# A change to a kernel

A Trainium2 kernel in raw Bass. Each change is traced through the code before it is run; then its result is given, and at the end why.

## The inputs

The reference program's inputs, by name, type and shape:

~~~text
x: float32 [128, 64, 128]
ctx_1024: float32 [128, 64, 128]
itok_BxS_0_4095: int32 [128, 64]
itok_BxS_0_511: int32 [128, 64]
L0_xattn_Wq: float32 [128, 128]
L0_xattn_bq: float32 [128]
L0_xattn_Wk: float32 [128, 128]
L0_xattn_bk: float32 [128]
L0_xattn_Wv: float32 [128, 128]
L0_xattn_bv: float32 [128]
L0_xattn_Wo: float32 [128, 128]
L0_xattn_bo: float32 [128]
L0_ffn_w1: float32 [512, 128]
L0_ffn_b1: float32 [512]
L0_ffn_w2: float32 [128, 512]
L0_ffn_b2: float32 [128]
L1_xattn_Wq: float32 [128, 128]
L1_xattn_bq: float32 [128]
L1_xattn_Wk: float32 [128, 128]
L1_xattn_bk: float32 [128]
L1_xattn_Wv: float32 [128, 128]
L1_xattn_bv: float32 [128]
L1_xattn_Wo: float32 [128, 128]
L1_xattn_bo: float32 [128]
L1_ffn_sim_matrix: float32 [128, 16]
L1_ffn_gates: float32 [16]
L1_ffn_q_proj: float32 [16, 128, 128]
L1_ffn_k_proj: float32 [16, 128, 128]
L1_ffn_v_proj: float32 [16, 128, 128]
L1_ffn_o_proj: float32 [16, 128, 128]
L2_xattn_Wq: float32 [128, 128]
L2_xattn_Wkv: float32 [16, 128]
L2_xattn_Wc: float32 [128, 128]
L2_ffn_attn_nw: float32 [128]
L2_ffn_attn_nb: float32 [128]
L2_ffn_wg: float32 [128, 8]
L2_ffn_inter_w: float32 [8, 128, 512]
L2_ffn_inter_b: float32 [8, 512]
L2_ffn_output_w: float32 [8, 512, 128]
L2_ffn_output_b: float32 [8, 128]
L2_ffn_res_inter_w: float32 [128, 512]
L2_ffn_res_inter_b: float32 [512]
L2_ffn_res_output_w: float32 [512, 128]
L2_ffn_res_output_b: float32 [128]
L2_ffn_res_coef: float32 [128, 2]
L3_xattn_kv_pos_ids: int32 [64]
L3_xattn_Wq: float32 [128, 128]
L3_xattn_Wkv: float32 [128, 256]
L3_xattn_Wo: float32 [128, 128]
L3_ffn_W_in: float32 [128, 512]
L3_ffn_b_in: float32 [512]
L3_ffn_W_out: float32 [512, 128]
L3_ffn_b_out: float32 [128]
~~~

## The kernel

This version passes the check below. Parts that the changes do not touch are left out, as marked.

~~~python
from contextlib import ExitStack
from collections import namedtuple
import concourse.bass as bass
import numpy as np
from concourse import mybir
ALU = mybir.AluOpType
ACT = mybir.ActivationFunctionType
AX_X = mybir.AxisListType.X
F32 = mybir.dt.float32
BF16 = mybir.dt.bfloat16
I32 = mybir.dt.int32
P = 128
D = 128
S = 64
H = 16
HD = D // H
TG = 4
GT = TG * P
SG = GT // S
LANES = 2
INV = 5
BANK = 512
# ... lines 23 to 31 left out
OneHot = namedtuple("OneHot", "top index hot")
class Chain:
    def __init__(self, eng, sem, i=None, per=0):
        self.eng, self.sem, self.i, self.per, self.n = eng, sem, i, per, 0
# ... lines 36 to 39 left out
    def wait(self, n=None):
        n = self.n if n is None else n
        self.eng.wait_ge(self.sem, n if self.i is None else self.per * self.i + n)
    def close(self):
        assert self.i is None or self.per == self.n, f"a round has {self.n} steps, not {self.per}"
def wait(eng, sem, value):
    if not isinstance(value, int) or value > 0:
        eng.wait_ge(sem, value)
def settle(eng, k):
    eng.sem_inc(k.settled, 1)
def pipeline(eng, count, parts, unroll=2, behind=2):
# ... lines 51 to 54 left out
        for lag, part in parts:
# ... lines 56 to 69 left out
def upto(value, most):
    return min(value, most) if isinstance(value, int) else value
# ... lines 72 to 86 left out
def layernorm(dve, k, h, g):
    for j in range(TG):
        t = TG * g + j
        last = dve.tensor_scalar(h[:, j, :], k.x[:, t, :], k.mv[:, t, 0:1], k.rstd[:, bass.ds(t, 1)],
                                 ALU.subtract, ALU.mult)
    return last
# ... lines 93 to 103 left out
        last = dve.bn_aggr(k.mvn[:, u, j, :], k.bn6[:, u, j, :])
# ... lines 105 to 123 left out
    chain = Chain(dve, s.stats_chain, g, tiles)
# ... lines 125 to 129 left out
        last = dve.bn_aggr(k.mvn[:, par, j, :], k.bn6[:, par, j, :])
# ... lines 131 to 147 left out
def four_transposes(pe, k, out, src):
    for j in range(TG):
        last = pe.transpose(out[:, P * j:P * j + P], src[:, j, :], k.ident[:, :])
    return last
# ... lines 152 to 158 left out
        block = ctx.enter_context(nc.Block())
        @block.sync
        def _(sp):
            x = k.dram["x"].rearrange("(t p) c -> p t c", p=P)
            for n in range(PIECES):
                sp.dma_start(k.x[:, TP * n:TP * n + TP, :], x[:, TP * n:TP * n + TP, :]).then_inc(loaded[n], 16)
            sp.dma_start(k.consts[:, :], k.dram["consts"]).then_inc(s.consts, 16)
        @block.gpsimd
        def _(pool):
            pool.memset(k.pad[:, :], 0.0).then_inc(k.started, 1)
# ... lines 169 to 190 left out
        def sb(name, shape, dt=F32):
            return ctx.enter_context(nc.sbuf_tensor(f"l0a_{name}", shape, dt))
# ... lines 193 to 197 left out
        ctxT = sb("ctxT", [P, LANES, GT])
        h = sb("h", [P, LANES, TG, D])
        hT = sb("hT", [P, LANES, GT])
# ... lines 201 to 209 left out
        ps = k.psum
        block = ctx.enter_context(nc.Block())
# ... lines 212 to 275 left out
        def _(pool):
            new_x_pool(pool, k, s, k.NG)
# ... lines 278 to 356 left out
def phase_l0_ffn(nc, k):
    d = k.dram
    FC = F0 // P
    with ExitStack() as ctx:
        def sb(name, shape, dt=F32):
            return ctx.enter_context(nc.sbuf_tensor(f"l0f_{name}", shape, dt))
# ... lines 363 to 376 left out
        qT = sb("qT", [P, 2, GT], BF16)
# ... lines 378 to 381 left out
        half = sb("half", [P, TG])
        zero_cols = 2048
        zero = sb("zero", [P, zero_cols])
        ps = k.psum
        psb = [p.bitcast(BF16) for p in ps]
        block = ctx.enter_context(nc.Block())
# ... lines 388 to 533 left out
def attention_core(nc, k, name, r, softmax_scale, wo_name, mask=None, bo=None):
    assert k.NT % TG == 0
    with ExitStack() as ctx:
        def sb(n, shape, dt=F32):
            return ctx.enter_context(nc.sbuf_tensor(f"{name}_{n}", shape, dt))
        s = sems(nc, ctx, name, "biased xn_ready stats_chain stats_ready mv_copied weights cleared q_ready v_ready score_psum max_ready "
                 "centred exp_ready pT_psum pT_ready o_psum rec_ready o_ready y_psum")
        wo = sb("wo", [P, D])
        orow = sb("orow", [P, D])
        kbd = sb("kbd", [P, 2, 2, 4, S])
        qT = sb("qT", [P, 2, P])
        vbd = sb("vbd", [P, 2, 2, H // 2, 32])
        top = sb("top", [P, 16])
# ... lines 547 to 550 left out
        ps = k.psum
        block = ctx.enter_context(nc.Block())
        scores = k.banks[:, 0:4, 0:4 * S].rearrange("p a (b n) -> p a b n", n=S)
        oT_psum, sum_psum = ps[6][:, 0:P], ps[6][:, P:2 * P]
        y_psum = ps[7].rearrange("p (t c) -> p t c", c=D)
        @block.sync
        def _(sp):
            sp.dma_start(wo[:, :], k.dram[wo_name]).then_inc(s.weights, 16)
            sp.dma_start(orow[:, :], k.dram[bo or "zero_row"]).then_inc(s.weights, 16)
# ... lines 560 to 590 left out
            def copy_mv(t, j):
                if j == TG - 1:
                    pool.wait_ge(s.stats_ready, t + 1)
                    settle(pool, k)
                    pool.tensor_copy(k.mv[:, bass.ds(t - TG + 1, TG), :], k.mvn[:, 0]).then_inc(s.mv_copied, TG)
            pipeline(pool, k.NT, [(5, copy_mv), (2, add_bias), (0, prepare), (2, prepare_v)], unroll=TG)
        @block.tensor
        def _(pe):
# ... lines 599 to 615 left out
            def turn(t, j):
# ... lines 617 to 623 left out
            def weigh(t, j):
# ... lines 625 to 632 left out
                for b in range(2):
                    for a in range(4):
                        for e in range(2):
                            last = pe.matmul(oT_psum[32 * a:32 * a + 32, S * b:S * b + S], vbd[:, par, b, 2 * a + e, :],
                                             pT[:, par, 2 * a + e, S * b:S * b + S], start=(e == 0), stop=(e == 1),
                                             skip_group_check=True)
                last.then_inc(s.o_psum, 1)
            def project(t, j):
                pe.wait_ge(s.o_ready, t + 1)
                if j == 0:
                    wait(pe, s.xn_ready, t)
                pe.matmul(y_psum[:, j, :], oT[:, j % 2], wo[:, :], start=True, stop=True).then_inc(s.y_psum, 1)
            pipeline(pe, k.NT, [(1, score), (2, turn), (4, project), (3, weigh)], unroll=TG)
        @block.scalar
        def _(act):
            def copy_pT(t, j):
                act.wait_ge(s.pT_psum, t + 1)
                wait(act, s.o_psum, t - 1)
                act.copy(pT[:, j % 2].rearrange("p a n -> p (a n)"), k.banks[:, 4:6, :].rearrange("p a n -> p (a n)")).then_inc(s.pT_ready, 1)
            def exp(t, j):
                act.wait_ge(s.centred, t + 1)
                all_heads = prob[:, j % 2].rearrange("p a n -> p (a n)")
                act.activation(all_heads, all_heads, ACT.Exp, scale=softmax_scale).then_inc(s.exp_ready, 1)
            pipeline(act, k.NT, [(2, copy_pT), (1, exp)], unroll=TG)
        @block.vector
        def _(dve):
            dve.wait_ge(s.weights, 16 * 2)
            def centre(t, j):
                par = j % 2
                dve.wait_ge(s.score_psum, t + 1)
                dve.tensor_reduce(top[:, :].rearrange("p (a b) -> p a b", a=4), scores, AX_X, ALU.max).then_inc(s.max_ready, 1)
# ... lines 664 to 668 left out
            def normalise(t, j):
                par = j % 2
                dve.wait_ge(s.o_psum, t + 1)
# ... lines 672 to 674 left out
                dve.tensor_tensor(oT[:, par], oT_psum, rec[:, :], ALU.mult).then_inc(s.o_ready, 1)
            def new_x(t, j):
# ... lines 677 to 696 left out
def residents(nc, k, ctx, name, segments=None):
    return Residents(
        qT=ctx.enter_context(nc.sbuf_tensor(f"{name}_qT", [P, k.NT * P], F32)),
        kT=ctx.enter_context(nc.sbuf_tensor(f"{name}_kT", [P, k.NT * P], F32)),
        v2=ctx.enter_context(nc.sbuf_tensor(f"{name}_v2", [P, 2 * k.NT, D // 2], F32)),
        segments=segments and ctx.enter_context(nc.sbuf_tensor(f"{name}_segments", [P, k.NT], F32)))
def store_v2(dve, k, r, g):
    for p in range(2):
        half = slice(64 * p, 64 * p + 64)
        out = r.v2[half, bass.ds(SG * g, SG), :].rearrange("k q (j n) -> k q j n", n=HD)
        psum = k.banks[half, 6:8, :].rearrange("k b (q j n) -> k (b q) j n", j=HD, n=2 * HD)[:, :, :, HD * p:HD * p + HD]
        last = dve.tensor_scalar(out, psum, 0.0, None, ALU.add)
    return last
CORE_SEMS = ("weights x_read biased xn_ready stats_chain stats_ready mv_copied q_ready k_ready v_ready score_psum max_ready "
# ... lines 711 to 724 stand in the diff
        self.rec = sb("rec", [P, P])
        self.oT = sb("oT", [P, 2, P])
        ps = k.psum
        self.score_banks = (ps[0], ps[1])
        self.scores = k.banks[:, 0:2, :].rearrange("p a (h n) -> p (a h) n", n=S)
        self.pT_banks = (ps[2], ps[3])
        self.oT_psum, self.sum_psum = ps[4][:, 0:P], ps[4][:, P:2 * P]
        self.y_psum = ps[5].rearrange("p (t c) -> p t c", c=D)
    def clear_v(self, pool, done):
        pool.memset(self.vbd[:, :, :, :, :].rearrange("p a b c d -> p (a b c d)"), 0.0).then_inc(done, 1)
    def score(self, pe, t, r, mask=None):
        s, j, u = self.s, r % TG, r // TG
        pe.wait_ge(s.q_ready, t - j + TG)
        pe.wait_ge(s.k_ready, t - j + TG)
        wait(pe, s.centred, t)
        if mask is not None:
            for a in range(2):
# ... lines 742 to 747 stand in the diff
                keys = slice(P * j + S * b, P * j + S * b + S)
                last = pe.matmul(self.score_banks[a][S * b:S * b + S, :], self.qT[rows, u, keys], self.kbd[rows, u, :, keys],
                                 start=mask is None, stop=True, skip_group_check=True)
        last.then_inc(s.score_psum, 1)
    def turn(self, pe, t, r):
        s = self.s
        pe.wait_ge(s.exp_ready, t + 1)
        wait(pe, s.pT_ready, t)
# ... lines 756 to 759 left out
    def weigh(self, pe, t, r):
        s, j, u = self.s, r % TG, r // TG
        pe.wait_ge(s.pT_ready, t + 1)
        pe.wait_ge(s.v_ready, t - j + TG)
        wait(pe, s.o_ready, t)
        for a in range(4):
            for e in range(2):
                pe.matmul(self.sum_psum[32 * a:32 * a + 32, :], self.k.pairsum[:, 32 * e:32 * e + 32], self.pT[:, r % 2, 2 * a + e, :],
                          start=(e == 0), stop=(e == 1), skip_group_check=True)
# ... lines 769 to 775 stand in the diff
    def project(self, pe, t, r):
        s, j = self.s, r % TG
        pe.wait_ge(s.o_ready, t + 1)
        if j == 0:
            wait(pe, s.xn_ready, t)
        pe.matmul(self.y_psum[:, j, :], self.oT[:, r % 2], self.wo[:, :], start=True, stop=True).then_inc(s.y_psum, 1)
    def exp(self, act, t, r):
        s = self.s
        act.wait_ge(s.centred, t + 1)
        all_heads = self.prob[:, r % 2].rearrange("p a n -> p (a n)")
        act.activation(all_heads, all_heads, ACT.Exp, scale=self.scale).then_inc(s.exp_ready, 1)
    def copy_pT(self, act, t, r):
        s = self.s
        act.wait_ge(s.pT_psum, t + 1)
        wait(act, s.o_psum, t - 1)
        act.copy(self.pT[:, r % 2].rearrange("p a n -> p (a n)"), self.k.banks[:, 2:4, :].rearrange("p a n -> p (a n)"))\
            .then_inc(s.pT_ready, 1)
    def centre(self, dve, t, r):
        s = self.s
        dve.wait_ge(s.score_psum, t + 1)
        dve.tensor_reduce(self.top[:, :], self.scores, AX_X, ALU.max).then_inc(s.max_ready, 1)
# ... lines 797 to 800 left out
    def normalise(self, dve, t, r):
        s = self.s
        dve.wait_ge(s.o_psum, t + 1)
# ... lines 804 to 806 left out
        dve.tensor_tensor(self.oT[:, r % 2], self.oT_psum, self.rec[:, :], ALU.mult).then_inc(s.o_ready, 1)
    def new_x(self, dve, t, r):
# ... lines 809 to 813 left out
        chain = Chain(dve, s.stats_chain, tile, 1)
# ... lines 815 to 835 left out
    def copy_mv(self, pool, t, r):
# ... lines 837 to 841 left out
    def v_slots(self, u, p):
        half = slice(64 * p, 64 * p + 64)
        return self.vbd[half, u].rearrange("k q (a e) (f n) -> k (q a) (e f) n", e=2, f=2)[:, :, 0:4:3, HD * p:HD * p + HD]
def phase_l1_attention(nc, k):
    with ExitStack() as ctx:
        def sb(name, shape, dt=F32):
            return ctx.enter_context(nc.sbuf_tensor(f"l1a_{name}", shape, dt))
        s = sems(nc, ctx, "l1a", CORE_SEMS + "var_ready std_ready rstd_ready bk_ready cleared ctx_loaded hT_psum hT_ready q_psum k_psum v_psum row_psum row_ready")
        orow = sb("orow", [P, D])
        core = AttentionCore(nc, k, ctx, s, "l1a", float(HD) ** -0.5, orow[:, :])
# ... lines 852 to 855 left out
        ctxT = sb("ctxT", [P, 2, GT])
        h = sb("h", [P, TG, D])
        hT = sb("hT", [P, GT])
        hq_bank, k_bank = k.psum[6], k.psum[7]
        WEIGHTS = 16 * 8
        block = ctx.enter_context(nc.Block())
# ... lines 862 to 869 left out
            def load(g, u):
                wait(sp, s.v_psum, TG * (g - 1))
                wait(sp, s.ctx_loaded, 16 * g)
                sp.dma_start(ctxT[:, u, :], k.dram["ctxT"][:, bass.ds(g * GT, GT)]).then_inc(s.ctx_loaded, 16)
            pipeline(sp, k.NG, [(0, load)])
        @block.gpsimd
        def _(pool):
            core.clear_v(pool, s.cleared)
            pool.wait_ge(s.row_ready, 1)
            pipeline(pool, k.NT, [(8, lambda t, r: core.copy_mv(pool, t, r)), (1, lambda t, r: core.add_bias(pool, t, r))],
                     unroll=RING, behind=8)
# ... lines 881 to 964 left out
    shape = [P, z.shape[1], z.shape[2]]
# ... lines 966 to 971 left out
def weave(eng, count, deepest, step, unroll=2, behind=2):
# ... lines 973 to 984 left out
def phase_l1_ffn(nc, k):
    E = 16
# ... lines 987 to 989 left out
    with ExitStack() as ctx:
        def sb(name, shape, dt=F32):
            return ctx.enter_context(nc.sbuf_tensor(f"l1f_{name}", shape, dt))
# ... lines 993 to 1002 left out
        hT = sb("hT", [P, 2, GT])
# ... lines 1004 to 1011 left out
        qT = sb("qT", [P, GT])
        kT = sb("kT", [P, GT])
# ... lines 1014 to 1020 left out
        ps = k.psum
        h_bank, att_bank, rw_bank, y_bank, q_bank, k_bank, v_bank, out_bank = ps
        block = ctx.enter_context(nc.Block())
# ... lines 1024 to 1041 left out
        def _(pool):
            pipeline(pool, k.NG, [(2, lambda g, m: xb_pool(pool, k, s, g, m)),
                                  (3, lambda g, m: x_copy_pool(pool, k, s, g, m))])
# ... lines 1045 to 1050 left out
            def turn(g):
                pe.wait_ge(s.h_ready, g + 1)
                wait(pe, s.rw_ready, g)
                four_transposes(pe, k, h_bank, h).then_inc(s.hT_psum, 1)
# ... lines 1055 to 1130 left out
            def copy_hT(g, m):
                act.wait_ge(s.hT_psum, g + 1)
                wait(act, s.xe_ready, E * (g - 1))
                act.copy(hT[:, m, :], h_bank).then_inc(s.hT_ready, 1)
# ... lines 1135 to 1149 left out
            def exp(g):
                act.wait_ge(s.c_ready, g + 1)
                act.activation(prob[:, :, :], prob[:, :, :], ACT.Exp, scale=float(D) ** -0.5).then_inc(s.exp_ready, 1)
            def copy_pT(g):
                act.wait_ge(s.pT_psum, g + 1)
                act.copy(pT[:, :, :].rearrange("p t n -> p (t n)"), att_bank).then_inc(s.pT_ready, 1)
# ... lines 1156 to 1181 left out
        def _(dve):
# ... lines 1183 to 1201 left out
            def norm(g):
                wait(dve, s.hT_psum, g)
                layernorm(dve, k, h, g).then_inc(s.h_ready, 1)
            def gate(g, chain, part):
# ... lines 1206 to 1227 left out
                elif part == 5:
# ... lines 1229 to 1233 left out
                    dve.tensor_tensor(rw[:, :, 0:E], shifted, wide(rec), ALU.mult).then_inc(s.rw_ready, 1)
                    chain.close()
            def weigh_x(g, m, e):
                if e % EC == 0:
                    dve.wait_ge(rwb_loaded[e // EC], 16 * (g + 1))
                if e == 0:
                    dve.wait_ge(s.hT_ready, g + 1)
                wait(dve, s.qkv_psum, E * g + e - NB + 1)
                dve.tensor_tensor(xe[:, e % NB, :], hT[:, m, :], rwb[:, m, e, :], ALU.mult).then_inc(s.xe_ready, 1)
# ... lines 1243 to 1247 left out
            def centre(g):
                dve.wait_ge(s.score_psum, g + 1)
                sc = att_bank.rearrange("p (t n) -> p t n", n=P)
                dve.tensor_reduce(c1[:, 0, :], sc, AX_X, ALU.max).then_inc(s.c_chain, 1)
# ... lines 1252 to 1255 left out
            def normalise(g):
                dve.wait_ge(s.exp_ready, g + 1)
                dve.tensor_reduce(c1[:, 1, :], prob[:, :, :], AX_X, ALU.add).then_inc(s.c_chain, 1)
# ... lines 1259 to 1263 left out
            def new_x(g, m):
                dve.wait_ge(s.yt_psum, g + 1)
                def add(xn):
                    dve.tensor_tensor(xn, k.xb[:, m], y_bank.rearrange("p (t c) -> p t c", c=D), ALU.add).then_inc(s.xn_ready, 1)
                x_update_dve(dve, k, s, g, m, add)
            def step(n, m, live):
                chain = Chain(dve, s.g_chain, n, 24)
                for e in range(E):
# ... lines 1272 to 1275 left out
                    if e == 5 and live(3):
                        new_x(n - 3, m(3))
                    if e == 7 and live(2):
                        centre(n - 2)
                    if e == 9 and live(2):
                        normalise(n - 2)
                    if 8 <= e <= 13 and live(0):
                        gate(n, chain, e - 8)
                if live(2):
# ... lines 1285 to 1416 stand in the diff
TWO_PI_LOW = 2 * np.pi - 6.28125
def l3_projections(nc, k, r):
    NP = k.NT + 1
    with ExitStack() as ctx:
        def sb(name, shape, dt=F32):
            return ctx.enter_context(nc.sbuf_tensor(f"l3p_{name}", shape, dt))
        s = sems(nc, ctx, "l3p", "var_ready std_ready rstd_ready weights t_chain angles_ready trig_ready table_ready ctx_loaded "
                 "h_ready hT_psum hT_ready q_psum q_chain q_roped qT_psum q_stored k_psum k_chain k_roped kT_psum k_stored v_psum v_stored")
        wq = sb("wq", [P, 2 * D])
# ... lines 1426 to 1433 left out
        ctxT = sb("ctxT", [P, 2, GT])
        ctx2 = sb("ctx2", [P, 2, SG, 2, S])
        h = sb("h", [P, TG, D])
        hT = sb("hT", [P, 2, GT])
        part = sb("part", [P, TG, D])
        qr = sb("qr", [P, TG, D])
        kr = sb("kr", [P, TG, D])
        ps = k.psum
        block = ctx.enter_context(nc.Block())
        @block.sync
        def _(sp):
            for dst, name in ((wq, "L3_xattn_Wq2"), (wk, "L3_xattn_Wk2"), (wv, "L3_xattn_Wv"), (posi, "positions"), (segi, "segments")):
                sp.dma_start(dst[:, :], k.dram[name]).then_inc(s.weights, 16)
            def load(g, m):
                wait(sp, s.v_psum, g - 1)
                wait(sp, s.ctx_loaded, 48 * g)
                group = k.dram["ctxT"][:, bass.ds(g * GT, GT)]
                sp.dma_start(ctxT[:, m, :], group).then_inc(s.ctx_loaded, 16)
                for copy in range(2):
                    sp.dma_start(ctx2[:, m, :, copy, :], group.rearrange("c (q n) -> c q n", n=S)).then_inc(s.ctx_loaded, 16)
            pipeline(sp, k.NG, [(0, load)])
        @block.tensor
        def _(pe):
            pe.wait_ge(s.weights, 16 * 5)
            def turn(g, m):
                pe.wait_ge(s.h_ready, g + 1)
                wait(pe, s.hT_ready, g)
                wait(pe, s.q_stored, g - 2)
                four_transposes(pe, k, ps[0], h).then_inc(s.hT_psum, 1)
# ... lines 1463 to 1467 left out
            def project(g, m):
                pe.wait_ge(s.ctx_loaded, 48 * (g + 1))
                wait(pe, s.k_roped, g)
                both(4, ctxT[:, m], wk).then_inc(s.k_psum, 1)
# ... lines 1472 to 1489 left out
        def _(act):
# ... lines 1491 to 1494 left out
            def copy_hT(g, m):
                act.wait_ge(s.hT_psum, g + 1)
                wait(act, s.q_psum, g - 1)
                act.copy(hT[:, m, :], ps[0]).then_inc(s.hT_ready, 1)
            def store_k(g, m):
                act.wait_ge(s.kT_psum, g + 1)
                settle(act, k)
                act.copy(r.kT[:, bass.ds(GT * g, GT)], ps[1]).then_inc(s.k_stored, 1)
            def store_q(g, m):
                act.wait_ge(s.qT_psum, g + 1)
                settle(act, k)
                act.copy(r.qT[:, bass.ds(GT * g, GT)], ps[0]).then_inc(s.q_stored, 1)
# ... lines 1507 to 1534 left out
            def norm(g, m):
                wait(dve, s.hT_psum, g)
                layernorm(dve, k, h, g).then_inc(s.h_ready, 1)
# ... lines 1538 to 1563 left out
            def store_v(g, m):
                dve.wait_ge(s.v_psum, g + 1)
                store_v2(dve, k, r, g).then_inc(s.v_stored, 1)
# ... lines 1567 to 1572 left out
        block = ctx.enter_context(nc.Block())
# ... lines 1574 to 1589 left out
        def copy(pool, t, par, used):
            wait(pool, used, t - 1)
            settle(pool, k)
            pool.tensor_copy(mask_b[:, par], masks[:, bass.ds(t, 1), :]).then_inc(ready, 1)
# ... lines 1594 to 1599 left out
def phase_l3_ffn(nc, k):
    FC = F0 // P
    with ExitStack() as ctx:
        def sb(name, shape, dt=F32):
            return ctx.enter_context(nc.sbuf_tensor(f"l3f_{name}", shape, dt))
        w = namedtuple("L3Ffn", "in_T win wout scale b_in b_out most inv hidden")(
            in_T=sb("in_T", [P, FC, D]), win=sb("win", [P, FC, P], BF16), wout=sb("wout", [P, FC, D]),
            scale=sb("scale", [P, 4, FC]), b_in=sb("b_in", [P, FC]), b_out=sb("b_out", [P, D]),
# ... lines 1608 to 1619 left out
def l3_ffn_scales(nc, k, w):
    FC = F0 // P
# ... lines 1622 to 1624 left out
        top = ctx.enter_context(nc.sbuf_tensor("l3s_top", [P, 2], F32))
        block = ctx.enter_context(nc.Block())
        @block.sync
        def _(sp):
            for dst, name in ((w.in_T, "L3_ffn_W_inT"), (w.wout, "L3_ffn_W_out")):
                sp.dma_start(dst[:, :, :].rearrange("p a b -> p (a b)"), k.dram[name]).then_inc(s.weights, 16)
            for dst, name in ((w.b_in, "L3_ffn_b_in"), (w.b_out, "L3_ffn_b_out")):
                sp.dma_start(dst[:, :], k.dram[name]).then_inc(s.weights, 16)
        @block.tensor
        def _(pe):
            pe.wait_ge(s.win_ready, 1)
            for c in range(FC):
                last = pe.transpose(k.psum[0][:, P * c:P * c + P], w.in_T[:, c, :], k.ident)
            last.then_inc(s.win_psum, 1)
        @block.scalar
        def _(act):
            finish_stats_act(act, k, s)
            act.wait_ge(s.win_psum, 1)
            act.copy(w.win[:, :, :].rearrange("p a b -> p (a b)"), k.psum[0])
        @block.gpsimd
        def _(pool):
            most_of_all(pool, s, w, 0)
# ... lines 1647 to 1681 left out
def l3_ffn_up(nc, k, w):
    FC = F0 // P
    with ExitStack() as ctx:
        def sb(name, shape, dt=F32):
            return ctx.enter_context(nc.sbuf_tensor(f"l3u_{name}", shape, dt))
# ... lines 1687 to 1690 left out
        top = sb("top", [P, 2])
        ps = k.psum
        block = ctx.enter_context(nc.Block())
        @block.tensor
        def _(pe):
            def turn(g, m):
                pe.wait_ge(s.h_ready, g + 1)
                wait(pe, s.split_ready, g - 1)
                four_transposes(pe, k, ps[m], h[:, m]).then_inc(s.hT_psum, 1)
# ... lines 1700 to 1723 left out
        def _(pool):
            most_of_all(pool, s, w, 1)
# ... lines 1726 to 1753 left out
def l3_ffn_down(nc, k, w):
    FC = F0 // P
    with ExitStack() as ctx:
        def sb(name, shape, dt=F32):
            return ctx.enter_context(nc.sbuf_tensor(f"l3d_{name}", shape, dt))
        s = sems(nc, ctx, "l3d", "scale_chain f_chain f_ready y_psum xb_ready xn_ready stored")
        f = sb("f", [P, 2, FC, GT])
        ps = k.psum
        out = k.dram["out"].rearrange("(t p) c -> p t c", p=P)
        block = ctx.enter_context(nc.Block())
# ... lines 1764 to 1801 left out
EXPERTS = 8
def phase_l2_ffn(nc, k):
    FC = F0 // P
    with ExitStack() as ctx:
        def sb(name, shape, dt=F32):
            return ctx.enter_context(nc.sbuf_tensor(f"l2f_{name}", shape, dt))
# ... lines 1808 to 1816 left out
def l2_ffn_gate(nc, k, w):
    FC = F0 // P
    N = EXPERTS + 2
    RING4 = 4
    with ExitStack() as ctx:
        def sb(name, shape, dt=F32):
            return ctx.enter_context(nc.sbuf_tensor(f"l2g_{name}", shape, dt))
# ... lines 1824 to 1832 left out
        both = sb("both", [P, k.NT])
# ... lines 1834 to 1841 left out
        hot = sb("hot", [P, 2, TG + 1, EXPERTS], BF16)
# ... lines 1843 to 1851 left out
        block = ctx.enter_context(nc.Block())
# ... lines 1853 to 1873 left out
            def copy_mv(g, m):
                pool.wait_ge(s.stats_ready, g + 1)
                settle(pool, k)
                pool.tensor_copy(k.mv[:, bass.ds(TG * g, TG), :], k.mvn[:, m % 2]).then_inc(s.mv_copied, 1)
# ... lines 1878 to 1881 left out
        def _(pe):
            pe.wait_ge(s.weights, 16 * 7)
            pe.wait_ge(s.consts_ready, 2)
            def turn(g, m):
                pe.wait_ge(s.h_ready, g + 1)
                wait(pe, s.aT_ready, g)
                four_transposes(pe, k, a_bank, h[:, m]).then_inc(s.aT_psum, 1)
# ... lines 1889 to 1907 left out
            def count(g, m):
# ... lines 1909 to 1912 left out
                E = EXPERTS
# ... lines 1914 to 1933 left out
            def exp(g, m):
                act.wait_ge(s.shift_ready, g + 1)
                act.activation(gates[:, m % 2].rearrange("p a b -> p (a b)"), gates[:, m % 2].rearrange("p a b -> p (a b)"), ACT.Exp)\
                    .then_inc(s.gate_exp, 1)
# ... lines 1938 to 1945 left out
        def _(dve):
# ... lines 1947 to 1974 left out
            def shift(g, m):
                chain = Chain(dve, s.g_chain, g, 12)
                G = gates[:, m % 2]
# ... lines 1978 to 1986 left out
            def gate(g, m):
# ... lines 1988 to 1990 left out
                G = gates[:, m % 2]
# ... lines 1992 to 2054 left out
def l2_ffn_experts(nc, k, w):
    FC = F0 // P
    C = min(GT, w.cap)
    CT = C // P
    per = w.cap // C
    with ExitStack() as ctx:
        def sb(name, shape, dt=F32):
            return ctx.enter_context(nc.sbuf_tensor(f"l2e_{name}", shape, dt))
# ... lines 2063 to 2067 left out
        rows = sb("rows", [P, 2, CT, D])
# ... lines 2069 to 2071 left out
        ps = k.psum
        items = EXPERTS * per
        block = ctx.enter_context(nc.Block())
# ... lines 2075 to 2078 left out
        def _(sp):
            def load(n, m):
                wait(sp, s.rT_psum, n - 1)
                wait(sp, s.rows_loaded, 16 * n)
                sp.dma_start(rows[:, m % 2], w.sent[bass.ds(C * n, C), :].rearrange("(t p) c -> p t c", p=P)).then_inc(s.rows_loaded, 16)
            pipeline(sp, items, [(0, load)], unroll=2 * per)
# ... lines 2085 to 2149 left out
        rows = ctx.enter_context(nc.sbuf_tensor("l2h_rows", [P, k.NT, D], F32))
        bn6 = ctx.enter_context(nc.sbuf_tensor("l2h_bn6", [P, k.NT, 6], F32))
        block = ctx.enter_context(nc.Block())
# ... lines 2153 to 2203 left out
    return np.concatenate([np.asarray(a, np.float32) for a in constant_parts().values()], axis=1)
def constant_columns():
    at, columns = 0, {}
# ... lines 2207 to 2210 left out
def build_program(nc, dram, tokens):
    NT = tokens // P
    with ExitStack() as ctx:
        k = Core()
        k.dram, k.NT, k.NG = dram, NT, NT // TG
        k.x = ctx.enter_context(nc.sbuf_tensor("x", [P, NT, D], F32))
        k.mv = ctx.enter_context(nc.sbuf_tensor("mean_var", [P, NT, 2], F32))
        k.rstd = ctx.enter_context(nc.sbuf_tensor("rstd", [P, NT], F32))
# ... lines 2219 to 2226 left out
        k.consts = ctx.enter_context(nc.sbuf_tensor("consts", [P, dram["consts"].shape[1]], F32))
        k.identb = ctx.enter_context(nc.sbuf_tensor("identb", [P, P], BF16))
        k.twinb = ctx.enter_context(nc.sbuf_tensor("twinb", [P, P], BF16))
        k.same2b = ctx.enter_context(nc.sbuf_tensor("same2b", [P, GT], BF16))
# ... lines 2231 to 2241 left out
        k.before = constant("before")
        k.token = constant("token")
        k.count16 = constant("count16")
        k.count128 = constant("count128")
# ... lines 2246 to 2250 left out
        k.headmask8 = constant("headmask8")
        k.twin = constant("twin")
        k.pairsum = constant("pairsum")
        k.banks = ctx.enter_context(nc.psum_tensor("banks", [P, 8, BANK], F32))
        k.psum = [k.banks[:, b, :] for b in range(8)]
# ... lines 2256 to 2266 left out
def kernel(**inputs):
# ... lines 2268 to 2274 left out
    lay = {"x": a["x"].reshape(tokens, D), "ctxT": a["ctx_1024"].reshape(tokens, D).T, "consts": constants()}
    for n in ("L0_xattn_Wq", "L0_xattn_Wk", "L0_xattn_Wv", "L0_xattn_Wo"):
        lay[n] = a[n]
    def rows(v):
# ... lines 2279 to 2290 left out
    lay["positions"] = _np.concatenate([pos, _np.tile(a["L3_xattn_kv_pos_ids"], 2)[:, None]], axis=1)
# ... lines 2292 to 2299 left out
    lay["L2_ffn_res_output_w"] = a["L2_ffn_res_output_w"].reshape(F0 // P, P, D).transpose(1, 0, 2).reshape(P, F0)
    lay["L2_ffn_res_output_b_x4"] = _np.tile(a["L2_ffn_res_output_b"], TG)[None, :]
    lay["L2_ffn_attn_nw"] = a["L2_ffn_attn_nw"][:, None]
    lay["L2_ffn_attn_nb"] = a["L2_ffn_attn_nb"][:, None]
    lay["L2_ffn_expert_sets"] = _np.concatenate([
        a["L2_ffn_inter_w"].reshape(8, P, F0),
        a["L2_ffn_output_w"].reshape(8, F0 // P, P, D).transpose(0, 2, 1, 3).reshape(8, P, F0),
        a["L2_ffn_inter_b"].reshape(8, F0 // P, P).transpose(0, 2, 1),
        _np.broadcast_to(a["L2_ffn_output_b"][:, None, :], (8, P, D))], axis=2).reshape(8 * P, -1)
# ... lines 2309 to 2315 stand in the diff
    for n in "qkvo":
        lay[f"L1_xattn_W{n}T"] = a[f"L1_xattn_W{n}"].T
    for n in "qk":
        lay[f"L1_xattn_b{n}"] = a[f"L1_xattn_b{n}"][:, None]
    lay["L1_xattn_bv"] = a["L1_xattn_bv"][:, None]
    lay["L1_xattn_bo"] = rows(a["L1_xattn_bo"])
    lay["L0_ffn_w1T"] = a["L0_ffn_w1"].T
    lay["L0_ffn_w2T"] = a["L0_ffn_w2"].T.reshape(F0 // P, P, D).transpose(1, 0, 2).reshape(P, F0)
    lay["L0_ffn_b1"] = rows(a["L0_ffn_b1"])
    lay["L0_ffn_b2"] = rows(a["L0_ffn_b2"])
    for n in ("L0_xattn_bq", "L0_xattn_bk", "L0_xattn_bo"):
        lay[n + "_x4"] = _np.tile(a[n], TG)[None, :]
# ... lines 2328 to 2337 left out
~~~

## The check

Each version is built for the chip and then run in the instruction-level simulator with its race detector on. The run must end, and the outputs must be finite and agree with the reference within bounds. A version can fail by a data race, a semaphore race, a deadlock, NaN or inf, wrong values, a read of memory that it has not written, or a refusal by the build. The simulator fills memory that was never written with NaN and refuses most reads of bytes that still belong to an earlier tile.

## Change 1, to the kernel above

~~~diff
--- before.py
+++ after.py
@@ -711,14 +711,14 @@
              "centred exp_ready pT_psum pT_ready o_psum rec_ready o_ready y_psum ")
 RING = 2 * TG
 class AttentionCore:
-    def __init__(self, nc, k, ctx, s, name, softmax_scale, bias=None):
+    def __init__(self, nc, k, ctx, s, name, softmax_scale, bias=None, v_pairs=H // 2):
         def sb(n, shape, dt=F32):
             return ctx.enter_context(nc.sbuf_tensor(f"{name}_{n}", shape, dt))
-        self.k, self.s, self.scale, self.bias = k, s, softmax_scale, bias
+        self.k, self.s, self.scale, self.bias, self.v_pairs = k, s, softmax_scale, bias, v_pairs
         self.wo = sb("wo", [P, D])
         self.qT = sb("qT", [P, 2, GT])
         self.kbd = sb("kbd", [P, 2, 8, GT])
-        self.vbd = sb("vbd", [P, 2, SG, H // 2, 32])
+        self.vbd = sb("vbd", [P, 2, SG, v_pairs, 32])
         self.top = sb("top", [P, H])
         self.prob = sb("prob", [P, 2, H, S])
         self.pT = sb("pT", [P, 2, 8, P])
@@ -742,6 +742,8 @@
                 rows = slice(64 * a, 64 * a + 64)
                 pe.matmul(self.score_banks[a], self.k.twinb[rows, :], mask[rows].unsqueeze(1).to_broadcast([64, 8, S]),
                           start=True, stop=False, skip_group_check=True)
+        else:
+            settle(pe, self.k)
         for a in range(2):
             rows = slice(64 * a, 64 * a + 64)
             for b in range(2):
@@ -769,7 +771,7 @@
         for b in range(2):
             for a in range(4):
                 for e in range(2):
-                    last = pe.matmul(self.oT_psum[32 * a:32 * a + 32, S * b:S * b + S], self.vbd[:, u, 2 * j + b, 2 * a + e, :],
+                    last = pe.matmul(self.oT_psum[32 * a:32 * a + 32, S * b:S * b + S], self.vbd[:, u, 2 * j + b, (2 * a + e) % self.v_pairs, :],
                                      self.pT[:, r % 2, 2 * a + e, S * b:S * b + S], start=(e == 0), stop=(e == 1),
                                      skip_group_check=True)
         last.then_inc(s.o_psum, 1)
@@ -1285,132 +1287,172 @@
                     for e in range(E):
                         weigh_ao(n - 2, m(2), e)
             weave(dve, k.NG, 3, step)
-def l2_projections(nc, k, r):
+def phase_l2_attention(nc, k):
     with ExitStack() as ctx:
         def sb(name, shape, dt=F32):
-            return ctx.enter_context(nc.sbuf_tensor(f"l2p_{name}", shape, dt))
-        s = sems(nc, ctx, "l2p", "var_ready std_ready rstd_ready weights ctx_loaded h_ready hT_psum hT_ready q_psum q_stored score_psum "
-                 "hot_chain hot_ready kvw_psum kvw_ready hotT_psum hotT_ready k_psum k_stored v_psum v_stored")
+            return ctx.enter_context(nc.sbuf_tensor(f"l2c_{name}", shape, dt))
+        s = sems(nc, ctx, "l2a", CORE_SEMS + "var_ready std_ready rstd_ready cleared shift_ready ctx_loaded h_ready hT_psum hT_ready "
+                 "q_psum q_copied choice_psum hot_chain hot_ready kvw_ready hotT_psum hotT_ready k_psum v_psum")
+        core = AttentionCore(nc, k, ctx, s, "l2a", float(HD) ** -0.5, v_pairs=2)
         wq = sb("wq", [P, D])
-        wkv = sb("wkv", [P, 2 * D])
-        ctxT = sb("ctxT", [P, 4, GT])
+        wkv = sb("wkv", [P, 2 * HD])
+        ctxT = sb("ctxT", [P, 2, GT])
+        shift = sb("shift", [P, k.NT])
         h = sb("h", [P, TG, D])
-        hT = sb("hT", [P, 2, GT])
+        hT = sb("hT", [P, GT])
         q = sb("q", [P, 2, GT])
-        kvw = sb("kvw", [P, 2, TG, 2 * D])
+        kw = sb("kw", [P, TG, H, HD])
+        vw = sb("vw", [P, TG, HD])
+        top = sb("top", [P, TG])
+        index = sb("index", [P, TG])
+        marks = sb("marks", [P, TG, S])
         hot = sb("hot", [P, TG, P])
-        top = sb("top", [P, 2, TG])
-        hotT = sb("hotT", [P, SG, 2, S])
-        ps = k.psum
+        hotT = sb("hotT", [P, GT])
+        q_bank, c_bank = k.psum[6], k.psum[7]
+        choice = c_bank[:, 0:TG * S].rearrange("p (t n) -> p t n", n=S)
+        kvw = c_bank[:, TG * S:TG * S + TG * 2 * HD].rearrange("p (t n) -> p t n", n=2 * HD)
+        WEIGHTS = 16 * 3
         block = ctx.enter_context(nc.Block())
+        def at_group(part):
+            return lambda t, r: part(t, r // TG) if r % TG == 0 else None
         @block.sync
         def _(sp):
-            sp.dma_start(wq[:, :], k.dram["L2_xattn_WqT"]).then_inc(s.weights, 16)
-            sp.dma_start(wkv[:, :], k.dram["L2_xattn_WkvT_heads"]).then_inc(s.weights, 16)
-            def load(g, m):
-                wait(sp, s.kvw_psum, g - 3)
+            for dst, name in ((wq, "L2_xattn_WqT"), (wkv, "L2_xattn_WkvT"), (core.wo, "L2_xattn_WcT")):
+                sp.dma_start(dst[:, :], k.dram[name]).then_inc(s.weights, 16)
+            def load(g, u):
+                wait(sp, s.kvw_ready, TG * (g - 1))
                 wait(sp, s.ctx_loaded, 16 * g)
-                sp.dma_start(ctxT[:, m, :], k.dram["ctxT"][:, bass.ds(g * GT, GT)]).then_inc(s.ctx_loaded, 16)
-            pipeline(sp, k.NG, [(1, load)], unroll=4, behind=4)
+                sp.dma_start(ctxT[:, u, :], k.dram["ctxT"][:, bass.ds(g * GT, GT)]).then_inc(s.ctx_loaded, 16)
+            pipeline(sp, k.NG, [(0, load)])
+        @block.gpsimd
+        def _(pool):
+            pool.memset(hot[:, :, :].rearrange("p t n -> p (t n)"), 0.0).then_inc(s.cleared, 1)
+            core.clear_v(pool, s.cleared)
+            def keep_q(at, u):
+                pool.wait_ge(s.q_copied, at + TG)
+                wait(pool, s.score_psum, at - TG)
+                pool.tensor_copy(core.qT[:, u, :], q[:, u, :]).then_inc(s.q_ready, TG)
+            pipeline(pool, k.NT, [(15, lambda t, r: core.copy_mv(pool, t, r)), (9, at_group(keep_q))], unroll=RING, behind=8)
         @block.tensor
         def _(pe):
-            pe.wait_ge(s.weights, 16 * 2)
-            def turn(g, m):
-                pe.wait_ge(s.h_ready, g + 1)
-                wait(pe, s.hT_ready, g)
-                four_transposes(pe, k, ps[0], h).then_inc(s.hT_psum, 1)
-            def keys(g, m):
-                pe.wait_ge(s.hotT_ready, g + 1)
-                pe.wait_ge(s.kvw_ready, g + 1)
-                pe.wait_ge(s.q_stored, upto(g + 3, k.NG))
-                wait(pe, s.k_stored, g)
-                for j in range(TG):
-                    last = pe.matmul(ps[1][:, P * j:P * j + P], kvw[:, m % 2, j, 0:D], hotT[:, 2 * j:2 * j + 2, 0, :],
+            pe.wait_ge(s.weights, WEIGHTS)
+            pe.wait_ge(s.cleared, 2)
+            def turn(at, u):
+                pe.wait_ge(s.h_ready, at + TG)
+                wait(pe, s.k_ready, at - TG)
+                four_transposes(pe, k, q_bank, h).then_inc(s.hT_psum, TG)
+            def queries(at, u):
+                pe.wait_ge(s.hT_ready, at + TG)
+                pe.matmul(q_bank, wq[:, :], hT[:, :], start=True, stop=True).then_inc(s.q_psum, TG)
+            def choose(at, u):
+                pe.wait_ge(s.q_copied, at + TG)
+                pe.wait_ge(s.ctx_loaded, 4 * at + 16)
+                wait(pe, s.v_ready, at)
+                for j in range(TG):
+                    pe.matmul(kvw[:, j, :], ctxT[:, u, P * j:P * j + P], wkv[:, :], start=True, stop=True)
+                for j in range(TG):
+                    for b in range(2):
+                        seq = slice(P * j + S * b, P * j + S * b + S)
+                        last = pe.matmul(choice[S * b:S * b + S, j, :], q[:, u, seq], ctxT[:, u, seq], start=True, stop=True)
+                last.then_inc(s.choice_psum, TG)
+            def turn_hot(at, u):
+                pe.wait_ge(s.hot_ready, at + TG)
+                pe.wait_ge(s.kvw_ready, at + TG)
+                four_transposes(pe, k, c_bank, hot).then_inc(s.hotT_psum, TG)
+            def values(at, u):
+                pe.wait_ge(s.hotT_ready, at + TG)
+                for b in range(SG):
+                    for p in range(2):
+                        last = pe.matmul(c_bank[64 * p:64 * p + 64, HD * b:HD * b + HD], hotT[:, S * b:S * b + S], vw[:, b // 2, :],
+                                         start=True, stop=True)
+                last.then_inc(s.v_psum, TG)
+            def keys(at, u):
+                pe.wait_ge(s.hotT_ready, at + TG)
+                pe.wait_ge(s.q_copied, upto(at + 2 * TG, k.NT))
+                for j in range(TG):
+                    last = pe.matmul(q_bank[:, P * j:P * j + P], kw[:, j].rearrange("p h n -> p (h n)"), hotT[:, P * j:P * j + P],
                                      start=True, stop=True)
-                last.then_inc(s.k_psum, 1)
-            def values(g, m):
-                wait(pe, s.v_stored, g)
-                for b in range(SG):
-                    last = pe.matmul(ps[6 + b // 4][:, D * (b % 4):D * (b % 4) + D], hotT[:, b], kvw[:, m % 2, b // 2, D:2 * D],
-                                     start=True, stop=True)
-                last.then_inc(s.v_psum, 1)
-            def queries(g, m):
-                pe.wait_ge(s.hT_ready, g + 1)
-                wait(pe, s.k_stored, g - 2)
-                wait(pe, s.q_stored, g)
-                pe.matmul(ps[1], wq[:, :], hT[:, m % 2, :], start=True, stop=True).then_inc(s.q_psum, 1)
-            def score(g, m):
-                pe.wait_ge(s.q_stored, g + 1)
-                pe.wait_ge(s.ctx_loaded, 16 * (g + 1))
-                wait(pe, s.hot_ready, g)
-                pe.matmul(ps[2], k.identb[:, :], k.same2b[:, :], start=True, stop=False, skip_group_check=True)
-                for j in range(TG):
-                    last = pe.matmul(ps[2][:, P * j:P * j + P], q[:, m % 2, P * j:P * j + P], ctxT[:, m, P * j:P * j + P],
-                                     start=False, stop=True, skip_group_check=True)
-                last.then_inc(s.score_psum, 1)
-            def project(g, m):
-                wait(pe, s.kvw_ready, g)
-                for j in range(TG):
-                    last = pe.matmul(ps[4 + j // 2][:, 2 * D * (j % 2):2 * D * (j % 2) + 2 * D], ctxT[:, m, P * j:P * j + P], wkv[:, :],
-                                     start=True, stop=True)
-                last.then_inc(s.kvw_psum, 1)
-            def turn_hot(g, m):
-                pe.wait_ge(s.hot_ready, g + 1)
-                wait(pe, s.hotT_ready, g)
-                four_transposes(pe, k, ps[3], hot).then_inc(s.hotT_psum, 1)
-            pipeline(pe, k.NG, [(0, turn), (4, keys), (4, values), (1, queries), (3, project), (2, score), (3, turn_hot)], unroll=4)
+                last.then_inc(s.k_psum, TG)
+            pipeline(pe, k.NT, [(11, lambda t, r: core.score(pe, t, r)), (12, lambda t, r: core.turn(pe, t, r)),
+                                (14, lambda t, r: core.project(pe, t, r)), (13, lambda t, r: core.weigh(pe, t, r)),
+                                (3, at_group(turn)), (4, at_group(queries)), (5, at_group(choose)), (7, at_group(turn_hot)),
+                                (8, at_group(values)), (9, at_group(keys))], unroll=RING, behind=8)
         @block.scalar
         def _(act):
             finish_stats_act(act, k, s)
-            def copy_hT(g, m):
-                act.wait_ge(s.hT_psum, g + 1)
-                wait(act, s.q_psum, g - 1)
-                act.copy(hT[:, m % 2, :], ps[0]).then_inc(s.hT_ready, 1)
-            def store_k(g, m):
-                act.wait_ge(s.k_psum, g + 1)
+            act.wait_ge(s.shift_ready, 1)
+            def norm(at, u):
+                wait(act, s.hT_psum, at)
                 settle(act, k)
-                act.copy(r.kT[:, bass.ds(GT * g, GT)], ps[1]).then_inc(s.k_stored, 1)
-            def store_q(g, m):
-                act.wait_ge(s.q_psum, g + 1)
-                wait(act, s.score_psum, g - 1)
-                settle(act, k)
-                act.copy(q[:, m % 2, :], ps[1])
-                act.copy(r.qT[:, bass.ds(GT * g, GT)], ps[1]).then_inc(s.q_stored, 1)
-            def copy_hotT(g, m):
-                act.wait_ge(s.hotT_psum, g + 1)
-                wait(act, s.v_psum, g)
-                for copy in range(2):
-                    last = act.copy(hotT[:, :, copy, :], ps[3].rearrange("p (b n) -> p b n", n=S))
-                last.then_inc(s.hotT_ready, 1)
-            pipeline(act, k.NG, [(0, copy_hT), (4, store_k), (1, store_q), (3, copy_hotT)], unroll=4)
+                for n in range(TG):
+                    last = act.activation(h[:, n, :], k.x[:, bass.ds(at + n, 1), :], ACT.Identity, bias=shift[:, bass.ds(at + n, 1)],
+                                          scale=k.rstd[:, bass.ds(at + n, 1)])
+                last.then_inc(s.h_ready, TG)
+            def copy_hT(at, u):
+                act.wait_ge(s.hT_psum, at + TG)
+                wait(act, s.q_psum, at)
+                act.copy(hT[:, :], q_bank).then_inc(s.hT_ready, TG)
+            def copy_q(at, u):
+                act.wait_ge(s.q_psum, at + TG)
+                wait(act, s.q_ready, at - TG)
+                wait(act, s.choice_psum, at - TG)
+                act.copy(q[:, u, :], q_bank).then_inc(s.q_copied, TG)
+            def copy_kvw(at, u):
+                act.wait_ge(s.choice_psum, at + TG)
+                wait(act, s.k_psum, at)
+                act.copy(vw[:, :, :], kvw[:, :, HD:2 * HD])
+                act.copy(kw[:, :, :, :], kvw[:, :, 0:HD].unsqueeze(2).to_broadcast([P, TG, H, HD])).then_inc(s.kvw_ready, TG)
+            def copy_hotT(at, u):
+                act.wait_ge(s.hotT_psum, at + TG)
+                wait(act, s.k_psum, at)
+                act.copy(hotT[:, :], c_bank).then_inc(s.hotT_ready, TG)
+            def spread_k(at, u, slots):
+                act.wait_ge(s.k_psum, at + TG)
+                wait(act, s.score_psum, at - TG)
+                for n in slots:
+                    last = act.activation(core.kbd[:, u, n, :], q_bank, ACT.Copy, scale=k.headmask8[:, n:n + 1])
+                return last
+            pipeline(act, k.NT, [(12, lambda t, r: core.copy_pT(act, t, r)), (11, lambda t, r: core.exp(act, t, r)),
+                                 (3, at_group(copy_hT)), (4, at_group(copy_q)), (5, at_group(copy_kvw)), (7, at_group(copy_hotT)),
+                                 (9, at_group(lambda at, u: spread_k(at, u, range(0, 4)))),
+                                 (10, at_group(lambda at, u: spread_k(at, u, range(4, 8)).then_inc(s.k_ready, TG))),
+                                 (0, at_group(norm))], unroll=RING, behind=8)
         @block.vector
         def _(dve):
             finish_stats_dve(dve, k, s)
-            def norm(g, m):
-                wait(dve, s.hT_psum, g)
-                layernorm(dve, k, h, g).then_inc(s.h_ready, 1)
-            def store_v(g, m):
-                dve.wait_ge(s.v_psum, g + 1)
-                store_v2(dve, k, r, g).then_inc(s.v_stored, 1)
-            def copy_kvw(g, m):
-                dve.wait_ge(s.kvw_psum, g + 1)
-                wait(dve, s.v_psum, g - 1)
-                dve.tensor_copy(kvw[:, m % 2].rearrange("p t n -> p (t n)"), k.banks[:, 4:6, :].rearrange("p b n -> p (b n)"))\
-                    .then_inc(s.kvw_ready, 1)
-            def choose(g, m):
-                chain = Chain(dve, s.hot_chain, g, 5)
-                dve.wait_ge(s.score_psum, g + 1)
-                wait(dve, s.hotT_psum, g)
-                first_max(dve, chain, ps[2].rearrange("p (t n) -> p t n", n=P), k.count128,
-                          OneHot(top=top[:, 0, :], index=top[:, 1, :], hot=hot[:, :, :]))
-                dve.sem_inc(s.hot_ready, 1)
-                chain.close()
-            pipeline(dve, k.NG, [(0, norm), (4, store_v), (3, copy_kvw), (2, choose)], unroll=4)
-def phase_l2_attention(nc, k):
-    with ExitStack() as ctx:
-        r = residents(nc, k, ctx, "l2")
-        l2_projections(nc, k, r)
-        attention_core(nc, k, "l2a", r, float(HD) ** -0.5, "L2_xattn_WcT")
+            dve.scalar_tensor_tensor(out=shift[:, :], in0=k.mv[:, :, 0], scalar=-1.0, in1=k.rstd[:, :], op0=ALU.mult, op1=ALU.mult)\
+                .then_inc(s.shift_ready, 1)
+            dve.wait_ge(s.cleared, 2)
+            def choose(at, u):
+                go = lambda ins: ins.then_inc(s.hot_chain, 1)
+                wide = lambda ap: ap.unsqueeze(2).to_broadcast([P, TG, S])
+                count = k.count128[:, S:P].unsqueeze(1).to_broadcast([P, TG, S])
+                dve.wait_ge(s.kvw_ready, at + TG)
+                go(dve.tensor_reduce(top[:, :], choice, AX_X, ALU.max))
+                dve.wait_ge(s.hot_chain, at + 1)
+                go(dve.tensor_tensor(marks[:, :, :], choice, wide(top[:, :]), ALU.is_equal))
+                dve.wait_ge(s.hot_chain, at + 2)
+                go(dve.tensor_tensor(marks[:, :, :], marks[:, :, :], count, ALU.mult))
+                dve.wait_ge(s.hot_chain, at + 3)
+                go(dve.tensor_reduce(index[:, :], marks[:, :, :], AX_X, ALU.min))
+                dve.wait_ge(s.hot_chain, at + 4)
+                wait(dve, s.hotT_psum, at)
+                for b in range(2):
+                    rows = slice(S * b, S * b + S)
+                    last = dve.tensor_tensor(hot[rows, :, rows], count[rows], wide(index[:, :])[rows], ALU.is_equal)
+                last.then_inc(s.hot_ready, TG)
+            def store_v(at, u):
+                dve.wait_ge(s.v_psum, at + TG)
+                wait(dve, s.o_psum, at - TG)
+                for p in range(2):
+                    half = slice(64 * p, 64 * p + 64)
+                    slots = core.vbd[half, u].rearrange("k q e (f n) -> k q (e f) n", f=2)[:, :, 0:4:3, HD * p:HD * p + HD]
+                    last = dve.tensor_copy(slots, c_bank[half, 0:SG * HD].rearrange("k (q n) -> k q n", n=HD).unsqueeze(2)
+                                           .to_broadcast([64, SG, 2, HD]))
+                last.then_inc(s.v_ready, TG)
+            pipeline(dve, k.NT, [(11, lambda t, r: core.centre(dve, t, r)), (13, lambda t, r: core.normalise(dve, t, r)),
+                                 (14, lambda t, r: core.new_x(dve, t, r)), (6, at_group(choose)), (8, at_group(store_v))],
+                     unroll=RING, behind=8)
 HALF = HD // 2
 LOOKBACK = 4
 TWO_PI_HIGH = 6.28125
@@ -2309,7 +2351,7 @@
     lay["L2_xattn_WqT"] = a["L2_xattn_Wq"].T
     lay["L2_xattn_WcT"] = a["L2_xattn_Wc"].T
     kv = a["L2_xattn_Wkv"].T
-    lay["L2_xattn_WkvT_heads"] = _np.concatenate([_np.tile(kv[:, :HD], H), _np.tile(kv[:, HD:], H)], axis=1)
+    lay["L2_xattn_WkvT"] = kv
     lay["L1_ffn_sim_matrix"] = a["L1_ffn_sim_matrix"]
     lay["L1_ffn_gates"] = rows(a["L1_ffn_gates"])
     lay["zero_row"] = _np.zeros((P, D), _np.float32)
~~~

### Trace

1. The diff, in order.
 - `AttentionCore.__init__` gains `v_pairs`, which sizes `vbd` as `[P, 2, SG, v_pairs, 32]`.
 - `score` gains `settle(pe, ...)` when there is no mask.
 - `weigh` indexes `vbd` with `(2 * a + e) % self.v_pairs`.
 - `l2_projections` with its `l2p` semaphores and residents goes, and so does the `attention_core` call. A fused `phase_l2_attention` replaces them, with core banks 0-5, `q_bank`=6, `c_bank`=7, new buffers `shift`, `kw`, `vw`, `index`, `marks`, and `hotT` in a new shape.
 - The host entry becomes `L2_xattn_WkvT`, `[128, 16]`.

2. `v_pairs`. With the default 8, 2a+e is at most 7, so the modulo changes nothing for other callers. With 2 the index is e. `store_v` splits 32 columns into f=2, n=16, merges (e f), takes 0:4:3, that is (e0,f0) and (e1,f1), at columns 8p..8p+7 of partition half p. That is the pattern of `v_slots`. There is one K/V head, so every a may use the same two slots. `clear_v` zeroes the rest, and DVE and PE both wait `s.cleared` at 2, which is the total of both pool memsets. Closed.

3. `settle` only increments `k.settled`; no printed line waits on it. `wkv` is `[P, 16]` and the host array is 128 by 16. PE waits `WEIGHTS` = 48 for three DMAs, `core.wo` included.

4. Who writes `shift`, and is `k.mv` safe? DVE computes mean·(-1)·rstd after `finish_stats_dve`. The end of that function is left out; the removed `layernorm` read the same `k.rstd` at the same place. ACT waits `shift_ready` 1 before `norm`. `copy_mv` later overwrites `k.mv`, but only after statistics that descend from `h_ready`, hence from `shift_ready`.

5. Lags of the group parts, at = 0, 4, 8. PE: `turn` trips 3, 7, 11; `queries` 4, 8, 12; `choose` 5, 9, 13; `turn_hot` 7, 11, 15; `values` 8, 12, 16; `keys` 9, 13, 17. Since unroll is 8, u = r//4 alternates 0, 1, matching SP's parity of g.

6. Bank 6, in PE order: turn(0), queries(0), turn(4), queries(4), keys(0), turn(8).
 - queries(0) waits `hT_ready` 4, so `copy_hT` has read.
 - turn(4) follows choose(0), which waited `q_copied` 4.
 - keys(0) waits `q_copied` at 8, so q(4) has left the bank.
 - turn(8) waits `k_ready` 4, given by the second half of `spread_k`; the ACT queue is FIFO, so slots 0-3 are read too.
 Can `upto(at + 2 * TG, k.NT)` with a symbolic `at` ask for more than NT? A steady trip below NT at lag 9 has a group start at most NT-12, giving NT-4. Drained trips would carry integers and be clipped.

7. Bank 7. choose(0) writes choice in columns 0-255 and kvw in 256-319. ACT waits `choice_psum` and copies; DVE waits `kvw_ready`, so the two readers never overlap. turn_hot(0) waits `hot_ready` 4 and `kvw_ready` 4. values(0) waits `hotT_ready`, so ACT has read the transposes. choose(4) waits `v_ready` 4, so `store_v` has read. Every output is a single start/stop matmul on its own columns or its own partition half, with no accumulation open; as the Trainium skill's PSUM page states, `first_mm` clears bits and not data. The kvw results survive the choice matmuls.

8. SBUF reuse.
 - h: `norm` at 4 waits `hT_psum` 4. hT: `copy_hT` waits `q_psum` at.
 - q[u]: copy_q(8) waits `q_ready` 4 and `choice_psum` 4, covering both readers of group 0.
 - qT and kbd[u]: group 8 waits `score_psum` 4, so scores of tiles 0-3 are over. vbd[u]: `o_psum` 4 likewise.
 - hotT, kw, vw: group 4 waits `k_psum` 4. PE issues values(0) before keys(0), and matmuls complete in program order per the TensorE page.
 - ctxT: load g=2 waits `kvw_ready` 4, after both uses. `choose` needs 4·at+16 = 16(g+1).
 - hot: DVE waits `hotT_psum` at before rewriting.

9. The chain on `hot_chain`: four increments per group, waits at+1 to at+4, with at = 4g. For group 4 these are 5, 6, 7, 8, following 4 left by group 0. Each DVE read-after-write of `top`, `marks`, `index` has its wait; overwriting `index` for group 4 follows `kvw_ready` 8, which follows PE's wait on `hot_ready` 4.

10. Values of the choice. `count128` is left out; its former use with 128 columns, and a product with equality followed by MIN, fit negative ascending numbers, so columns 64-127 are negative as well. The minimum is then the first maximum. `hot[rows, :, rows]` fills only the diagonal blocks; off-diagonal blocks stay zero from the memset. Transposed, keys gives channels by queries and values gives 64 queries on partitions 64p. The `same2b` mask is no longer needed, as each choice matmul only covers its own sequence.

11. Operands. `hot` inputs `count[rows]` and `index[rows]` both start at 0 or both at 64. PSUM reads use one PSUM input per DVE instruction. Pool only touches SBUF. Does `norm`'s input `[P, 1, D]` against an output `[P, D]` matter? The kept `tensor_copy(mask_b[:, par], masks[:, bass.ds(t, 1), :])` seems to take the same form on Pool; for `activation` no printed line decides, and element counts agree.

12. Deadlock. Trip 9: PE choose(4) needs store_v(0) of DVE trip 8 and q(4) of ACT trip 8; then keys(0). ACT trip 9 `copy_kvw(4)` needs both, then spreads. DVE choose(4) in trip 10. Trip 11: score(0) needs `q_ready` 4 (Pool trip 9) and `k_ready` 4 (ACT trip 10); centre(0), then exp(0). Trip 12: turn, `copy_pT`, values(4), store_v(4). Trip 13: weigh(0), then choose(8), whose `v_ready` 8 came in trip 12; keys(4) needs q(8) of ACT trip 12, whose `q_ready` 4 is old. Trip 14: project(0) stands before weigh(1) and needs normalise(0) of trip 13. keep_q(8) in Pool trip 17 needs `score_psum` 4 from trip 14. copy_mv for tile 3 in Pool trip 18 follows new_x in trip 17. Every wait points to an earlier trip or an earlier place in the same trip.

13. Tail: group NT-4 has `keys` waiting for `q_copied` NT, which its own `copy_q` supplies. The body of `pipeline` is left out; kept calls already use lags above `behind` (5 against 2). The negative-value concern is met by `behind=8`, at least as large as any subtraction used.

14. Space: `vbd` takes 4 KiB here against 32 KiB at eight pairs, and the residents go, so no sum is required. The riskiest new access is PE `keys` writing bank 6 between two other groups' uses; `pe.wait_ge(s.q_copied, upto(at + 2 * TG, k.NT))` and `turn`'s `k_ready` wait close it. What remains open is the unprinted helpers, the activation rank and a changed layernorm rounding, all minor. The forecast is a pass.

Verdict before the run: it passes the check (chance of passing: 77 in 100).

### Result

The version passed the check. It also gave the right result on a Trainium2 chip.

## Why change 1 passed

A near version failed with a data race:

~~~text
PsumBankConflict: PSUM bank conflict (core 0): Activation READ(banks) and the earlier DVE READ(banks) both use PSUM bank 7, partitions 0-31, and nothing orders them: the earlier instruction is DVE instruction #2994 and engine Activation is only synchronized with DVE instructions through #2993.
Prior Instruction I-11575 : DVE TensorReduce wait:S[l2a_choice_psum]>=4 out=[dt.float32@l2c_top_set:[[4, 128], [1, 4]]] in=[dt.float32@banks_set+3584:[[4096, 128], [64, 4], [1, 64]]] op=AluOpType.max axis=AxisListType.X  update:S[l2a_hot_chain]++1
[cut]
~~~

From that version to this one:

~~~diff
--- before.py
+++ after.py
@@ -1428,5 +1428,5 @@
                 wide = lambda ap: ap.unsqueeze(2).to_broadcast([P, TG, S])
                 count = k.count128[:, S:P].unsqueeze(1).to_broadcast([P, TG, S])
-                dve.wait_ge(s.choice_psum, at + TG)
+                dve.wait_ge(s.kvw_ready, at + TG)
                 go(dve.tensor_reduce(top[:, :], choice, AX_X, ALU.max))
                 dve.wait_ge(s.hot_chain, at + 1)
~~~

The place most easily broken is bank 7 after `choose` on PE. It holds `choice` in columns 0-255 and `kvw` in 256-319. One event, `choice_psum`, makes both ready, and two engines read them: ACT in `copy_kvw`, DVE in `choose`. `dve.wait_ge(s.kvw_ready, at + TG)` holds DVE until ACT's second copy has raised `kvw_ready`. In the other direction, `turn_hot` waits `hot_ready`, and ACT's next read there, `copy_hotT`, waits `hotT_psum`.

The near version differs only in waiting `s.choice_psum` at that line. Its message shows this: DVE `TensorReduce` with `wait:S[l2a_choice_psum]>=4` reads `banks_set+3584` (bank 7), and an unordered Activation READ hits the same bank, partitions 0-31. The message cuts off ACT's instruction; `copy_kvw`, released by the same semaphore, is the likely one.

The deciding rule is in the message and in the Trainium skill's PSUM page: two engines on one bank and quadrant must be ordered, reads against reads and disjoint columns included. That page measured ScalarE-read with VectorE-read raising the error on silicon. The near version on a chip: not run. The passing version gave the right result on one.

The trace in hindsight. The forecast was right. Step 7 decided it: it set ACT and DVE on bank 7 and closed the pair with `kvw_ready`. Step 14 named `keys` on bank 6 as the riskiest access, though the near version's fault was on bank 7.

One false number, step 14: "against 32 KiB at eight pairs". 2 x 8 x 8 x 32 x 4 bytes is 16 KiB per partition; 4 KiB for two pairs is right.

Steps 4, 10 and 13 rested on left-out lines: the end of `finish_stats_dve`, the sign of `count128`, the body of `pipeline`. Step 11 left the ACT operand's rank open. The simulator pass settles these doubts for the check, and the chip result agrees.

To carry over. When a fused phase packs two results into one PSUM bank for two engines to read, check that one engine's read waits on the other's, since a shared wait on the producing matmul orders neither and disjoint columns do not help.
